# A change to a kernel

A Trainium2 kernel in raw Bass. Each change is traced through the code before it is run; then its result is given, and at the end why.

## The inputs

From the reference program:

~~~python
kernel_name = 'mk_conv_preact_d4_conv_nchw16_02b452'
~~~

The reference program's inputs, by name, type and shape:

~~~text
x: float32 [4, 16, 512, 512]
L0_conv_blk1_w1: float32 [1, 3, 5, 5]
L0_conv_blk1_b1: float32 [1]
L0_conv_blk1_w2: float32 [1, 3, 5, 5]
L0_conv_blk1_b2: float32 [1]
L0_conv_blk1_w3: float32 [1, 3, 5, 5]
L0_conv_blk1_b3: float32 [1]
L0_conv_blk1_a: float32 []
L0_conv_blk1_b: float32 []
L0_conv_blk1_c: float32 []
L0_conv_blk2_w1: float32 [1, 3, 5, 5]
L0_conv_blk2_b1: float32 [1]
L0_conv_blk2_w2: float32 [1, 3, 5, 5]
L0_conv_blk2_b2: float32 [1]
L0_conv_blk2_w3: float32 [1, 3, 5, 5]
L0_conv_blk2_b3: float32 [1]
L0_conv_blk2_a: float32 []
L0_conv_blk2_b: float32 []
L0_conv_blk2_c: float32 []
L1_conv_weight_int8: float32 [16, 16, 3, 3]
L1_conv_scale_weight: float32 [16]
L1_conv_bias: float32 [16]
L3_conv_w_real: float32 [16, 16, 3, 3]
L3_conv_w_imag: float32 [16, 16, 3, 3]
L3_conv_b_real: float32 [16]
L3_conv_b_imag: float32 [16]
~~~

## The kernel

This version passes the check below. Parts that the changes do not touch are left out, as marked.

~~~python
from contextlib import ExitStack
import numpy as np
import concourse.bass as bass
from concourse import mybir
F32 = mybir.dt.float32
F16 = mybir.dt.float16
ALU = mybir.AluOpType
ACT = mybir.ActivationFunctionType
AX = mybir.AxisListType
NB, NC, NH, NW = 4, 16, 512, 512
PAD = 8
PW = NW + 2 * PAD
RW = 2 * PW
DX = [-8, -4, -2, -1, 0, 1, 2, 4, 8]
GS = 32.0
YS = 1024.0
WS = 1024.0
NPIX = 2 * NH * NW
MAGIC = 12582912.0
def split16(a):
    hi = a.astype(np.float16)
    return hi, (a - hi.astype(np.float64)).astype(np.float16)
def constants():
# ... lines 24 to 27 left out
    for var, (start, out0) in enumerate([(0, 0), (56, 64), (NH - 32, NH - 16)]):
# ... lines 29 to 42 left out
    th = 2 * np.pi / NW
    for p in range(128):
        r, ch = p // 16, p % 16
# ... lines 46 to 66 left out
    for pi in range(2):
        for k in range(2):
            win = 2 * (128 * k + np.arange(128)) + pi
# ... lines 70 to 76 left out
    phi = np.zeros((48, 64, 128))
    for o in range(16):
        for r in range(8):
            hh = 8 * np.arange(64) + r
# ... lines 81 to 87 stand in the diff
    h = 128 * np.arange(4)[None, :] + np.arange(128)[:, None]
    hcs = np.zeros((128, 4, 32), np.float32)
    hcs[:, :, 0:3] = np.stack([np.ones((128, 4)), np.cos(th * h), np.sin(th * h)], 2)
# ... lines 91 to 98 left out
class Count:
    def __init__(self, sem):
        self.sem, self.n = sem, 0
    def add(self, inc):
        self.n += inc
        return (self, self.n)
class Queue:
    def __init__(self):
        self.ops, self.seen = [], {}
    def wait(self, *tokens):
        for t in tokens:
            if t is None:
                continue
            count, value = t
            if self.seen.get(id(count), 0) < value:
                self.seen[id(count)] = value
                self.ops.append(lambda e, s=count.sem, v=value: e.wait_ge(s, v))
    def do(self, fn, count=None, inc=1, waits=()):
        self.wait(*waits)
        if count is None:
            self.ops.append(fn)
            return None
        self.ops.append(lambda e: fn(e).then_inc(count.sem, inc))
        return count.add(inc)
# ... lines 123 to 125 left out
def build(nc, a, k, out):
    x = a["x"]
    xs = nc.dram_tensor("xs", (NB, NC // 2, NH, 2, RW), F16).ap()
    ys = nc.dram_tensor("ys", (NB, NC // 2, NH, 2, RW), F16).ap()
    x1 = nc.dram_tensor("x1", (NB, NH, NC, NW), F32).ap()
    x2 = nc.dram_tensor("x2", (NB, NH, NC, NW), F32).ap()
    x3 = nc.dram_tensor("x3", (NB, NH, NC, NW), F32).ap()
    mom = nc.dram_tensor("mom", (NB, 4, 3, NC, NW), F32).ap()
    def dram(t, off, ap):
        return bass.AP(tensor=t.tensor, offset=t.offset + off, ap=ap)
    top = ExitStack()
    with top:
        counts = []
        def count(name):
            counts.append(Count(top.enter_context(nc.semaphore(name))))
            return counts[-1]
        sp, act, dve, pool, pe = (Queue() for _ in range(5))
        queues = {"sp": sp, "act": act, "dve": dve, "pool": pool, "pe": pe}
        ch = {n: count("step_" + n) for n in queues}
        last = [None]
        def step(name, fn):
            last[0] = queues[name].do(fn, ch[name], 16 if name == "sp" else 1, [last[0]])
            return last[0]
        def barrier():
            tokens = [(c, c.n) for c in counts if c.n]
            for q in queues.values():
                q.wait(*tokens)
            last[0] = None
# ... lines 154 to 156 left out
        def sb(ctx, name, shape, dt):
            return ctx.enter_context(nc.sbuf_tensor(name, shape, dt))
        def ps(ctx, name, shape, dt=F32):
            return ctx.enter_context(nc.psum_tensor(name, shape, dt))
        ones = sb(top, "ones", [128, 128], F32)
        pt = sb(top, "pt", [128, 64], F32)
        wc = sb(top, "wc", [128, 2, 2, 3, 9, 32], F16)
        cscale = sb(top, "cscale", [128, 2], F32)
        cbias = sb(top, "cbias", [128, 2], F32)
# ... lines 166 to 199 left out
        def weights0(ctx):
# ... lines 201 to 206 left out
            c2 = sb(ctx, "c2", [128, 16], F32)
            s0 = sb(ctx, "s0", [128, 2, 2], F32)
            tf = sb(ctx, "tf", [128, 3, 9, 32], F32)
# ... lines 210 to 216 stand in the diff
                for d, nm in enumerate("abc"):
                    sp.do(lambda e, d=d, blk=blk, pre=pre: e.dma_start(wd[:, blk, d, :], a[f"{pre}w{d + 1}"].rearrange("a k y x -> (a k y) x")), wl, 16)
                    sp.do(lambda e, d=d, blk=blk, nm=nm, pre=pre: e.dma_start(pv[:, blk, d:d + 1], dram(a[pre + nm], 0, [[0, 128], [1, 1]])), wl, 16)
                    sp.do(lambda e, d=d, blk=blk, pre=pre: e.dma_start(pv[:, blk, 3 + d:4 + d], dram(a[f"{pre}b{d + 1}"], 0, [[0, 128], [1, 1]])), wl, 16)
            sp.do(lambda e: e.dma_start(emb[:, :, :], k["emb"]), wl, 16)
# ... lines 222 to 227 stand in the diff
                        step("dve", lambda e, blk=blk, d=d, to=to, fr=fr, n=n: e.tensor_scalar(
                            we[:, blk, d, to:to + n], wd[:, blk, d, fr:fr + n], pv[0:15, blk, d:d + 1], None, ALU.mult))
            for d in range(3):
                step("pe", lambda e, d=d: e.matmul(p1[0:27, 0:18], emb[:, d, :], we[:, :, d, :], start=d == 0, stop=d == 2))
# ... lines 232 to 242 stand in the diff
            step("pe", lambda e: e.matmul(p1[:, 32:34], ones[0:27, :], c2[0:27, 13:15], start=True, stop=True))
            for blk in range(2):
                inverse(p1[:, 32 + blk:33 + blk], c2, s0[:, blk, :])
                sc = GS if blk == 0 else YS
# ... lines 247 to 249 left out
                dve.wait(t3)
# ... lines 251 to 257 left out
        def weights13(ctx, psum):
# ... lines 259 to 297 left out
            def part0():
                pe.wait(loaded)
                step("pe", lambda e: e.matmul(p1[:, 0:432], rep[:, :], w16[:, :, :].rearrange("p j n -> p (j n)"), start=True, stop=True))
            def part1():
                dve.wait(loaded)
# ... lines 303 to 328 left out
            def part3():
# ... lines 330 to 348 left out
                tt(vm[:, 1], vf[:, :, :], vm[:, 0], ALU.subtract)
                ts(blhs[:, :], blhs[:, :], sv[0:2, 0:1], ALU.mult, GS, ALU.mult)
                ts(sv[:, 1:2], sv[:, 1:2], 1.0 / GS)
# ... lines 352 to 357 stand in the diff
            yield [apart(fn) for fn in (part0, part1, part2, part3)]
        def norm_input(ctx):
            xin = [sb(ctx, f"a_x{i}", [128, 2, 2048], F32) for i in range(2)]
            h = sb(ctx, "a_hl", [128, 8, 2, PW], F16)
            st = sb(ctx, "a_st", [128, 8, 6], F32)
            m = sb(ctx, "a_mv", [128, 1, 2], F32)
            mm = sb(ctx, "a_mr", [128, 2], F32)
            p1 = ps(ctx, "a_p", [128, 512])
            ld = [count(f"a_ld{i}") for i in range(2)]
            sd = count("a_sd")
            a_hi, a_lo, a_bn, a_g, a_pad = (count("a_" + n) for n in ("hi", "lo", "bn", "g", "pad"))
            lo_t, hi_t, g_t, xs_t, tok = {}, {}, {}, {}, {}
            d = f_t[0][:, 0:1]
            def load(i):
                b, g = divmod(i, 8)
                src = x[b, 2 * g:2 * g + 2].rearrange("c (p r) w -> p c (r w)", r=4)
                tok[i] = sp.do(lambda e: e.dma_start(xin[i % 2][:, :, :], src), ld[i % 2], 16, [lo_t.get(i - 2)])
# ... lines 375 to 377 left out
            def v0(i):
                for j in range(8):
                    t = dve.do(lambda e, j=j: e.bn_stats(st[:, j, :], xin[i % 2][:, j // 4, 512 * (j % 4):512 * (j % 4) + 512]), a_bn, 1, [tok[i]])
                last[0] = t
                step("dve", lambda e: e.bn_aggr(m[:, 0, :], st[:, :, :].rearrange("p a b -> p (a b)")))
            def p0(i):
                step("pe", lambda e: e.matmul(p1[:, 0:1], ones[:, :], m[:, :, 0], start=True, stop=True))
            def v1(i):
                step("dve", lambda e: e.tensor_scalar(mm[:, 0:1], p1[:, 0:1], 1.0 / 128, None, ALU.mult))
                step("dve", lambda e: e.tensor_tensor(d, m[:, :, 0], mm[:, 0:1], ALU.subtract))
                step("dve", lambda e: e.scalar_tensor_tensor(d, d, d, m[:, :, 1], ALU.mult, ALU.add))
            def p1_(i):
                step("pe", lambda e: e.matmul(p1[:, 1:2], ones[:, :], d, start=True, stop=True))
            def v2(i):
                step("dve", lambda e: e.tensor_scalar(f_t[1][:, 0:1], p1[:, 1:2], 1.0 / 128, None, ALU.mult))
                root(f_t[1][:, 0:1], rstd[:, 0:1], 1, eps5)
                t = step("dve", lambda e: e.tensor_scalar(mm[:, 1:2], rstd[:, 0:1], GS, None, ALU.mult))
                xv = xin[i % 2][:, :, :].rearrange("p c n -> p (c n)")
                g_t[i] = dve.do(lambda e: e.tensor_scalar(xv, xv, mm[:, 0:1], mm[:, 1:2], ALU.subtract, ALU.mult), a_g, 1, [t])
                last[0] = g_t[i]
            def s2(i):
                xr, (hi, lo) = views(i)
                hi_t[i] = act.do(lambda e: e.activation(hi, xr, ACT.Copy), a_hi, 1, [g_t[i], (sd, sd.n) if sd.n else None])
            def v3(i):
                xr, (hi, lo) = views(i)
                lo_t[i] = dve.do(lambda e: e.tensor_tensor(lo, xr, hi, ALU.subtract), a_lo, 1, [hi_t[i]])
            def s3(i):
                hv = h[:, :, :, :].rearrange("p r l w -> p (r l) w")
                pool.do(lambda e: e.tensor_copy(hv[:, :, 0:PAD], hv[:, :, 2 * PAD:PAD:-1]), a_pad, 1, [lo_t[i]])
                t = pool.do(lambda e: e.tensor_copy(hv[:, :, PAD + NW:PW], hv[:, :, PW - PAD - 2:PW - 2 * PAD - 2:-1]), a_pad, 1)
# ... lines 408 to 577 stand in the diff
            for b in range(NB):
                step("dve", lambda e, b=b: e.tensor_tensor(tmp[:, 8 * b:8 * b + 8], tab[:, 8 * b:8 * b + 8], pt[:, 8:16], ALU.mult))
            return step("dve", lambda e: e.tensor_reduce(dst, tmp[:, 0:32].rearrange("p (b g) -> p b g", g=8), AX.X, ALU.add))
        @phase
        def _(ctx):
# ... lines 583 to 588 left out
            qr = sb(ctx, "d_qr", [128, 4], F32)
            qb = sb(ctx, "d_qb", [128, 4], F32)
            p1 = ps(ctx, "d_p", [128, 512])
            pp = ps(ctx, "d_pp", [128, 4, 512])
            G = 5
            NG = 17
            NXD = 4
            xin = [sb(ctx, f"d_x{i}", [128, G, NW], F32) for i in range(NXD)]
            qt = [sb(ctx, f"d_q{i}", [128, G, NW + 2], F16) for i in range(2)]
            tq = [sb(ctx, f"d_t{i}", [128, NW], F32) for i in range(3)]
            te = [sb(ctx, f"d_e{i}", [128, NW], F32) for i in range(3)]
            st = [sb(ctx, f"d_st{i}", [128, 85, 6], F32) for i in range(2)]
            mv = sb(ctx, "d_mv", [128, 4, 3, 2], F32)
            ld = [count(f"d_ld{i}") for i in range(NXD)]
# ... lines 603 to 632 left out
            NI = NB * NG
            x_t, pe_t, ev_t, q_t, o_t = {}, {}, {}, {}, {}
            agg_t = {}
            def load(i):
                b, g = divmod(i, NG)
                src = dram(x1[b], 6 * G * g * NC * NW, [[NW, 128], [6 * NC * NW, G], [1, NW]])
                return sp.do(lambda e: e.dma_start(xin[i % NXD][:, :, :], src), ld[i % NXD], 16,
                             [(sd[i % NXD], sd[i % NXD].n) if i >= NXD else None, x_t.get(G * (i - NXD + 1) - 1)])
# ... lines 641 to 655 stand in the diff
                pe.wait(q_t[n], ev_t.get(n - 4))
                for dx in range(3):
                    for wl in range(2):
                        pe_t[i] = pe.do(lambda e, dx=dx, wl=wl: e.matmul(
# ... lines 660 to 662 left out
            def add(n):
                i, w_ = divmod(n, G)
                b, g = divmod(i, NG)
                xi, e3, pg = xin[i % NXD], te[n % 3], pp[:, n % 4, :]
                xw = xi[:, w_, :]
# ... lines 668 to 670 left out
                if w_ == G - 1:
                    base = x2[b]
# ... lines 673 to 679 left out
            def measure(n):
                i, w_ = divmod(n, G)
                b, g = divmod(i, NG)
                s, xw = st[b % 2], xin[i % NXD][:, w_, :]
                x_t[n] = dve.do(lambda e: e.bn_stats(s[:, G * g + w_, :], xw), d_bn, 1, [o_t[n], agg_t.get(b - 2)])
                if (g, w_) == (NG - 1, G - 1):
# ... lines 686 to 705 stand in the diff
            w8 = pt[:, 16:24]
            rhs = f_t[0]
            step("dve", lambda e: e.tensor_scalar(own_v[:, :, :], mv[:, :, 0, :], pt[:, 24:25], None, ALU.mult))
# ... lines 709 to 724 left out
            barrier()
        @phase
        def _(ctx):
# ... lines 728 to 737 stand in the diff
            mv3 = sb(ctx, "e_mv", [128, 64, 2], F32)
            pv = ps(ctx, "e_pv", [128, 4, 512])
            po = ps(ctx, "e_po", [128, 3, 512])
            pm = ps(ctx, "e_pm", [128, 512])
            ld = [count(f"e_ld{i}") for i in range(NXE)]
            sd = [count(f"e_sd{i}") for i in range(NXE)]
            ms = [count(f"e_ms{i}") for i in range(2)]
            e_g, e_hi, e_lo, e_pv, e_vh, e_vl, e_po, e_x, e_bn, e_pm, e_mo = (
                count("e_" + n) for n in ("g", "hi", "lo", "pv", "vh", "vl", "po", "xx", "bn", "pm", "mo"))
            step("sp", lambda e: e.dma_start(band[:, :], k["band"]))
            step("sp", lambda e: e.dma_start(hcs[:, :, :], k["hcs"]))
            step("dve", lambda e: e.scalar_tensor_tensor(nb[:, :], mean[:, 0:32], -1.0, rstd[:, 0:32], ALU.mult, ALU.mult))
            for q_ in (pe, act):
# ... lines 751 to 757 stand in the diff
                return sp.do(lambda e: e.dma_start(xin[i % NXE][:, :, :], src), ld[i % NXE], 16,
                             [(sd[i % NXE], sd[i % NXE].n) if i >= NXE else None, bn_t.get(i - NXE)])
            def cols(j):
                return max(0, 128 * j - 8), min(512, 128 * j + 136)
            tok = {z: load(z) for z in range(4)}
# ... lines 763 to 770 left out
            def first(i):
                h, v = hl[i % 3], vl[i % 2]
                for wb in range(4):
                    n = 4 * i + wb
                    pg = pv[:, n % 4, :]
                    pe.wait(lo_t[i], pv_t.get(n - 4))
                    for hb in range(4):
                        c0, c1 = cols(hb)
                        for l in range(2):
                            t = pe.do(lambda e, pg=pg, hb=hb, l=l, wb=wb, c0=c0, c1=c1: e.matmul(
                                pg[:, c0:c1], h[:, l, hb, 128 * wb:128 * wb + 128], band[:, c0 - 128 * hb + 8:c1 - 128 * hb + 8],
                                start=(hb == 0 and l == 0), stop=(hb == 3 and l == 1), skip_group_check=True),
                                e_pv if (hb, l) == (3, 1) else None)
                    if wb == 3:
# ... lines 785 to 790 stand in the diff
            def second(i):
                b, c = divmod(i, NC)
                xi, v, s = xin[i % NXE], vl[i % 2], st[i % 2]
# ... lines 794 to 800 stand in the diff
                            t = pe.do(lambda e, pg=pg, hb=hb, l=l, wb=wb, c0=c0, c1=c1: e.matmul(
                                pg[:, c0:c1], v[:, l, wb, 128 * hb:128 * hb + 128], band[:, c0 - 128 * wb + 8:c1 - 128 * wb + 8],
                                start=(wb == 0 and l == 0), stop=(wb == 3 and l == 1), skip_group_check=True),
                                e_po if (wb, l) == (3, 1) else None)
# ... lines 805 to 811 left out
            def third(i):
                b, c = divmod(i, NC)
                xi = xin[i % NXE]
                pe.wait(x_t[4 * i + 3], mo_t.get(i - 1))
# ... lines 816 to 821 left out
                dst = dram(x3, (b * NH * NC + c) * NW, [[NC * NW, 128], [128 * NC * NW, 4], [1, NW]])
# ... lines 823 to 838 left out
            barrier()
# ... lines 840 to 851 left out
            barrier()
        @phase
        def _(ctx):
            fm = sb(ctx, "f_m", [128, 2, 4], F32)
            fr = sb(ctx, "f_r", [128, 2, 4], F32)
            one = sb(ctx, "f_one", [128, 1], F32)
            NXF = 10
            xin = [sb(ctx, f"f_x{i}", [128, NW], F32) for i in range(NXF)]
# ... lines 860 to 864 left out
            mt = [sb(ctx, f"f_mt{i}", [128, 2, 6, 128], F16) for i in range(2)]
            mw = [sb(ctx, f"f_mw{i}", [128, 2, 96], F32) for i in range(2)]
            mwh = [sb(ctx, f"f_mwh{i}", [128, 2, 96], F16) for i in range(2)]
            kk = [sb(ctx, f"f_kk{i}", [128, 18], F32) for i in range(2)]
# ... lines 869 to 875 stand in the diff
            kp = ps(ctx, "f_kp", [128, 512])
# ... lines 877 to 882 stand in the diff
            dve.wait(fc_t)
            step("dve", lambda e: e.memset(one[:, :], 1.0))
            step("dve", lambda e: e.tensor_scalar(ci[:, :, :, :], cs[:, :, :, :], sv[:, 1:2], None, ALU.mult))
# ... lines 886 to 890 left out
            for q_ in (dve, pe, act, pool):
                q_.wait(ready)
            items = [("sum", b, 0) for b in range(NB)] + [("row", b, ht) for ht in range(64) for b in range(NB)]
            NI = len(items)
            hl_free, gT_free, qh_free, tp_free, qp_free, kp_free, g_t, hi_t = ({} for _ in range(8))
            k_t, y_t, t_t, p_t, add_t, o_t = ({} for _ in range(6))
            lo_t, gT_t, ql_t, mt_t, mt_free, e_t, mw_free = ({} for _ in range(7))
            def load(i):
                kind, b, ht = items[i]
                if kind == "sum":
                    src = dram(mom[b], 0, [[NW, 48], [48 * NW, 4], [1, NW]])
                    return sp.do(lambda e: e.dma_start(sx[:, b, :, :], src), sl[b], 16)
                src = dram(x3[b], 128 * ht * NW, [[NW, 128], [1, NW]])
                return sp.do(lambda e: e.dma_start(xin[i % NXF][:, :], src), ld[i % NXF], 16,
                             [(sd[i % NXF], sd[i % NXF].n) if sd[i % NXF].n else None])
            tok = {}
# ... lines 907 to 944 left out
            def turn(i):
# ... lines 946 to 948 left out
                pe.wait(lo_t[i], tp_free.get(i - 2))
# ... lines 950 to 956 left out
            def hilbert(i):
                n = rows_of(i)
                T, qq = gT[i % 2], qh[i % 3]
                pe.wait(gT_t[i], qp_free.get(i - 1))
# ... lines 961 to 971 left out
            def mix(i):
# ... lines 973 to 979 left out
                pe.wait(ql_t[i], lo_t[i], mt_t[ht] if kind == "row" else None, kp_free.get(i - 1))
# ... lines 981 to 1003 left out
                    return t
                extra = []
# ... lines 1006 to 1012 stand in the diff
                pe.wait(t_t.get(i - 1))
                tc = product(1, 2, 3)
# ... lines 1015 to 1019 left out
                for z in range(2):
                    y_t[i] = act.do(lambda e, z=z: e.activation(a0[0:n, z], P[0:n, 0, 256 * z:256 * z + 256], ACT.Identity,
                                                                bias=k_[0:n, 16 + z:17 + z], scale=inv), f_y0_, 1, [t0, k_t[i], o_t.get(i - 2)])
                p_t[i] = (tc, ts_)
            def waves(i):
                kind, b, ht = items[i]
# ... lines 1026 to 1036 left out
            def finish(i):
                kind, b, ht = items[i]
                n = rows_of(i)
                a0, a1, xi = y0[i % 2], t1[i % 2], xin[i % NXF]
# ... lines 1041 to 1049 stand in the diff
                          sd[i % NXF], 16, [t])
                o_t[i] = t
            for z in range(NB + 5):
                tok[z] = load(z)
# ... lines 1054 to 1075 left out
            barrier()
        blk = top.enter_context(nc.Block())
# ... lines 1078 to 1108 left out
~~~

## The check

Each version is built for the chip and then run in the instruction-level simulator with its race detector on. The run must end, and the outputs must be finite and agree with the reference within bounds. A version can fail by a data race, a semaphore race, a deadlock, NaN or inf, wrong values, a read of memory that it has not written, or a refusal by the build. The simulator fills memory that was never written with NaN and refuses most reads of bytes that still belong to an earlier tile.

## Change 1, to the kernel above

~~~diff
--- before.py
+++ after.py
@@ -81,7 +81,8 @@
             phi[o, :, r * 16 + o] = -16
             phi[16 + o, :, r * 16 + o] = -16 * np.cos(th * hh)
             phi[32 + o, :, r * 16 + o] = -16 * np.sin(th * hh)
-    c["phi"] = np.stack(split16(phi), 1)
+    hi, lo = split16(phi)
+    c["phi"] = np.concatenate([hi, hi, lo[16:48]])
     c["id16"] = np.eye(128, dtype=np.float16)
     c["id32"] = np.eye(128, dtype=np.float32)
     c["band"] = (np.abs(np.arange(144)[None, :] - 8 - np.arange(128)[:, None]) <= 8).astype(np.float16)
@@ -210,7 +211,6 @@
             p1 = ps(ctx, "p1", [128, 512])
             p3 = ps(ctx, "p3", [128, 3, 2, 512])
             wl = count("w0_ld")
-            step("dve", lambda e: e.memset(ones[:, :], 1.0))
             step("dve", lambda e: e.memset(we[:, :, :, :], 0.0))
             for blk in range(2):
                 pre = f"L0_conv_blk{blk + 1}_"
@@ -222,6 +222,7 @@
             loaded = sp.do(lambda e: e.dma_start(sel[:, :, :, :], k["sel"]), wl, 16)
             yield
             dve.wait(loaded)
+            pe.wait(loaded)
             for blk in range(2):
                 for d, runs in enumerate([[(2, 0, 5)], [(1, 0, 2), (4, 2, 1), (6, 3, 2)], [(0, 0, 2), (4, 2, 1), (7, 3, 2)]]):
                     for to, fr, n in runs:
@@ -232,11 +233,13 @@
             step("dve", lambda e: e.tensor_copy(cc[:, :, :].rearrange("p b d -> p (b d)"), p1[0:27, 0:18]))
             ready = last[0]
             for var in range(3):
+                yield
                 for col in range(32):
                     t3 = pe.do(lambda e, var=var, col=col: e.matmul(
                         p3[:, var, col // 16, 18 * (col % 16):18 * (col % 16) + 18], sel[:, var, col, :],
                         cc[:, :, :].rearrange("p b d -> p (b d)"), start=True, stop=True),
                         ch["pe"] if (var, col) == (2, 31) else None, 1, [ready])
+            yield t3
             for blk in range(2):
                 step("dve", lambda e, blk=blk: e.tensor_tensor(c2[0:27, 4:13], cc[:, blk, :], cc[:, blk, :], ALU.mult))
                 step("dve", lambda e, blk=blk: e.tensor_reduce(c2[0:27, 13 + blk:14 + blk], c2[0:27, 4:13], AX.X, ALU.add))
@@ -352,6 +355,7 @@
             def apart(fn):
                 def run():
                     other, last[0] = last[0], chain[0]
+                    pe.wait(other)
                     fn()
                     chain[0], last[0] = last[0], other
                 return run
@@ -408,170 +412,199 @@
                 b, g = divmod(i, 8)
                 dst = xs[b, g].rearrange("(p r) c w -> p (r c w)", r=4)
                 xs_t[i] = sp.do(lambda e: e.dma_start(dst, h[:, :, :, :].rearrange("p r l w -> p (r l w)")), sd, 16, [t])
-            return xs_t, ((v0, p0), (v1, p1_), (v2, s2), (v3, s3)), load, p1
+            return xs_t, ((v0, p0), (v1, p1_), (v2, s2), (v3, s3)), load, p1, xin, lo_t
         x1min = sb(top, "x1min", [128, 64], F32)
         x1max = sb(top, "x1max", [128, 64], F32)
         mv1 = sb(top, "mv1", [128, 32, 2], F32)
-        def block(blk, src, xs_t=None, stages=None, load_x=None, parts=None):
-            with ExitStack() as ctx:
-                n_ = f"c{blk}_"
-                win = [sb(ctx, f"{n_}w{i}", [128, 16, RW], F16) for i in range(3)]
-                tt_ = [sb(ctx, f"{n_}t{i}", [128, 512], F32) for i in range(3)]
-                ld = [count(f"{n_}ld{i}") for i in range(3)]
-                sd = [count(f"{n_}sd{i}") for i in range(2)]
-                c_pe, c_act, c_hi, c_lo, c_pad = (count(n_ + n) for n in ("pe", "act", "hi", "lo", "pad"))
-                pp = ps(ctx, n_ + "p", [128, 4, 512])
-                if blk == 0:
-                    yt = [sb(ctx, f"{n_}y{i}", [128, 4, 2, PW], F16) for i in range(2)]
-                    for z in (0, 1, 2, 3):
-                        stages[z][0](1), stages[z][1](1)
-                    load_x(3)
-                    for z in (0, 1):
-                        stages[z][0](2), stages[z][1](2)
-                else:
-                    xt = [sb(ctx, f"{n_}x{i}", [128, 4, 512], F32) for i in range(2)]
-                    xd = [count(f"{n_}xd{i}") for i in range(2)]
-                    st = sb(ctx, n_ + "st", [128, 8, 6], F32)
-                NU = NB * 16
-                pe_t, ev_t, out_t = {}, {}, {}
-                agg = [None]
-                def load(u):
-                    b, pq = divmod(u, 16)
-                    p, half = divmod(pq, 2)
-                    buf, c = win[u % 3], ld[u % 3]
-                    waits = [pe_t.get(u - 3)]
-                    if blk == 0:
-                        waits += [xs_t[8 * b + g] for g in range(max(0, p - 1), min(8, p + 2))]
-                    for j in range(4):
-                        chn = 2 * p - 1 + j
-                        chn = 1 if chn < 0 else (NC - 2 if chn >= NC else chn)
-                        base = src[b, chn // 2, :, chn % 2, :]
-                        one = (0, 0) if half == 0 else (NH - 32, 15)
-                        r0, k0 = (8, 1) if half == 0 else (16 * 16 - 8, 0)
-                        dst = buf[32 * j:32 * j + 32, :, :]
-                        sp.do(lambda e, dst=dst, base=base, r0=r0, k0=k0: e.dma_start(
-                            dst[:, k0:k0 + 15, :], dram(base, 2 * r0 * RW, [[2 * RW, 32], [32 * RW, 15], [1, RW]])), c, 16, waits)
-                        t = sp.do(lambda e, dst=dst, base=base, one=one: e.dma_start(
-                            dst[:, one[1], :], dram(base, 2 * one[0] * RW, [[2 * RW, 32], [1, RW]])), c, 16)
-                    return t
-                def rows(t, u, j, m, row, chan):
-                    b, pq = divmod(u, 16)
-                    p, half = divmod(pq, 2)
-                    return dram(t, b * NC * NH * NW + (2 * p + m) * chan + (256 * half + 16 * j) * row,
-                                [[row, 16], [64 * row, 4], [1, NW]])
-                tok = {0: load(0), 1: load(1)}
-                for u in range(NU):
-                    if blk == 1 and u + 2 < NU:
-                        tok[u + 2] = load(u + 2)
-                    half = u % 2
-                    nxt = (u + 1) // 2 + 2
-                    buf = win[u % 3]
-                    if blk == 1:
-                        xw = xt[u % 2]
-                        for j, m in ((j, m) for j in range(4) for m in range(2)):
-                            xtok = sp.do(lambda e, xw=xw, u=u, j=j, m=m: e.dma_start(
-                                xw[32 * j + m:32 * j + 32:2, :, :], rows(x, u, j, m, NW, NH * NW)), xd[u % 2], 16,
-                                [(sd[u % 2], sd[u % 2].n) if u >= 2 else None])
-                    for g in range(4):
-                        n = 4 * u + g
-                        pg = pp[:, n % 4, :]
-                        between = ()
-                        if blk == 0 and nxt < 8 * NB and g // 2 == half:
-                            between = stages[(g + 2) % 4]
-                            between[0](nxt)
-                        if blk == 0 and u in (1, 3) and g < 2:
-                            between = (None, parts[u - 1 + g])
-                            if g == 1:
-                                between[1]()
-                        pe.wait(tok[u], ev_t.get(n - 4))
-                        for di, dx in enumerate(DX):
-                            for ps_i, (wl, xl) in enumerate(((0, 0), (0, 1), (1, 0))):
-                                for j in range(4):
-                                    bk = 4 * g + j
-                                    var = 0 if (half, bk) == (0, 0) else (2 if (half, bk) == (1, 15) else 1)
-                                    op = (lambda e, pg=pg, j=j, wl=wl, xl=xl, var=var, di=di, dx=dx, ps_i=ps_i, bk=bk, buf=buf: e.matmul(
-                                        pg[32 * j:32 * j + 32, :], wc[:, blk, wl, var, di, :],
-                                        buf[:, bk, xl * PW + PAD + dx:xl * PW + PAD + dx + NW],
-                                        start=(di == 0 and ps_i == 0), stop=(di == 8 and ps_i == 2), tile_position=(0, 32 * j)))
-                                    fin = di == 8 and ps_i == 2 and j == 3
-                                    t = pe.do(op, c_pe if fin else None)
-                        if g == 3:
-                            pe_t[u] = t
-                        if between and between[0]:
-                            between[1](nxt)
-                        elif between and g == 0:
-                            between[1]()
-                        tl = tt_[n % 3]
-                        ev_t[n] = act.do(lambda e, tl=tl, pg=pg: e.activation(
-                            tl[:, :], pg, ACT.Tanh, bias=cbias[:, blk:blk + 1], scale=cscale[:, blk:blk + 1]), c_act, 1,
-                            [t, out_t.get(n - 3)])
-                        if blk == 0:
-                            y = yt[u % 2]
-                            hi, lo = y[:, g, 0, PAD:PAD + NW], y[:, g, 1, PAD:PAD + NW]
-                            th = dve.do(lambda e, hi=hi, tl=tl: e.tensor_scalar(hi, tl[:, :], YS, None, ALU.mult), c_hi, 1,
-                                        [ev_t[n], (sd[u % 2], sd[u % 2].n) if u >= 2 and g == 0 else None])
-                            out_t[n] = dve.do(lambda e, hi=hi, lo=lo, tl=tl: e.scalar_tensor_tensor(
-                                lo, tl[:, :], YS, hi, ALU.mult, ALU.subtract), c_lo, 1, [th])
-                        else:
-                            xg = xw[:, g, :]
-                            out_t[n] = dve.do(lambda e, xg=xg, tl=tl: e.tensor_tensor(xg, tl[:, :], xg, ALU.add), c_lo, 1, [ev_t[n], xtok])
-                            bt = dve.do(lambda e, xg=xg, g=g, half=half: e.bn_stats(st[:, 4 * half + g, :], xg), c_hi, 1, [out_t[n], agg[0]])
-                    if blk == 0:
-                        yv = y[:, :, :, :].rearrange("p r l w -> p (r l) w")
-                        pool.do(lambda e, hv=yv: e.tensor_copy(hv[:, :, 0:PAD], hv[:, :, 2 * PAD:PAD:-1]), c_pad, 1, [out_t[4 * u + 3]])
-                        pt_ = pool.do(lambda e, hv=yv: e.tensor_copy(hv[:, :, PAD + NW:PW], hv[:, :, PW - PAD - 2:PW - 2 * PAD - 2:-1]), c_pad, 1)
-                        b, pq = divmod(u, 16)
-                        yd = ys[b, pq // 2].rearrange("(q g j v) m w -> q j (v m) g w", q=2, g=4, j=4)[half]
-                        for j in range(4):
-                            sp.do(lambda e, y=y, yd=yd, j=j: e.dma_start(
-                                yd[j], y[32 * j:32 * j + 32].rearrange("p r l w -> p r (l w)")),
-                                sd[u % 2], 16, [pt_])
-                        if u + 2 < NU:
-                            tok[u + 2] = load(u + 2)
-                        if half == 0 and nxt + 2 < 8 * NB:
-                            load_x(nxt + 2)
-                    else:
-                        xa = xw[:, :, :].rearrange("p g w -> p (g w)")
-                        dve.do(lambda e, xa=xa, u=u: e.tensor_reduce(x1max[:, u:u + 1], xa, AX.X, ALU.max), c_hi, 1, [bt])
-                        dve.do(lambda e, xa=xa, u=u: e.tensor_reduce(x1min[:, u:u + 1], xa, AX.X, ALU.min), c_hi, 1, [bt])
-                        if half == 1:
-                            agg[0] = dve.do(lambda e, u=u: e.bn_aggr(mv1[:, u // 2, :], st[:, :, :].rearrange("p a b -> p (a b)")), c_hi, 1, [bt])
-                        for j, m in ((j, m) for j in range(4) for m in range(2)):
-                            sp.do(lambda e, xw=xw, u=u, j=j, m=m: e.dma_start(
-                                rows(x1, u, j, m, NC * NW, NW), xw[32 * j + m:32 * j + 32:2, :, :]), sd[u % 2], 16, [out_t[4 * u + 3]])
-                barrier()
         with ExitStack() as ctx:
-            xs_t, stages, load_x, psum = norm_input(ctx)
+            xs_t, stages, load_x, psum, xa, lo_t = norm_input(ctx)
             w13 = weights13(ctx, psum)
             next(w13)
+            NU = NB * 16
+            tt_ = [sb(ctx, f"c_t{i}", [128, 512], F32) for i in range(3)]
+            yt = [sb(ctx, f"c_y{i}", [128, 4, 2, PW], F16) for i in range(2)]
+            st = sb(ctx, "c_st", [128, 8, 6], F32)
+            ld = [count(f"c_ld{i}") for i in range(3)]
+            sd = [[count(f"c{k}_sd{i}") for i in range(2)] for k in range(2)]
+            xd = [count(f"c_xd{i}") for i in range(2)]
+            c_pe, c_act, c_hi, c_lo, c_pad = (count("c_" + n) for n in ("pe", "act", "hi", "lo", "pad"))
+            pe_t, ev_t, out_t, ys_t, tok, xtok, mm_t = {}, {}, {}, {}, {}, {}, {}
+            agg = [None]
+            dve.do(lambda e: e.memset(ones[:, :], 1.0))
             with ExitStack() as inner:
                 w0 = weights0(inner)
-                next(w0)
+                cell = [None]
+                def more():
+                    other, last[0] = last[0], cell[0]
+                    t = next(w0, None)
+                    cell[0], last[0] = last[0], other
+                    return t
                 load_x(0)
+                more()
                 load_x(1)
                 parts = next(w13)
-                next(w0)
-                for z in stages:
-                    z[0](0), z[1](0)
+                (v0, p0), (v1, p1), (v2, s2), (v3, s3) = stages
+                v0(0), p0(0), v1(0), p1(0)
+                more()
+                v2(0), s2(0)
+                more()
+                v3(0), s3(0)
                 load_x(2)
-                last[0] = None
-                drained = [(c, c.n) for c in ch.values() if c.n]
-                for q_ in (sp, act, pe, dve, pool):
-                    q_.wait(*drained)
-            block(0, xs, xs_t, stages, load_x, parts)
-        block(1, ys)
+                v0(1), p0(1), v1(1)
+                more()
+                p1(1), v2(1), s2(1)
+                sel_free = more()
+                v3(1), s3(1)
+                load_x(3)
+                v0(2), p0(2), v1(2), p1(2)
+                more()
+                drained = cell[0]
+            win = [sb(ctx, f"c_w{i}", [128, 16, RW], F16) for i in range(3)]
+            pp = ps(ctx, "c_p", [128, 4, 512])
+            def place(u):
+                blk, r = divmod(u, NU)
+                b, pq = divmod(r, 16)
+                return blk, b, pq // 2, pq % 2
+            def load(u):
+                blk, b, p, half = place(u)
+                src = ys if blk else xs
+                buf, c = win[u % 3], ld[u % 3]
+                near = range(max(0, p - 1), min(8, p + 2))
+                waits = [pe_t.get(u - 3)]
+                if blk:
+                    waits += [ys_t[16 * b + 2 * g + q] for g in near for q in range(2)]
+                else:
+                    waits += [xs_t[8 * b + g] for g in near]
+                if u < 3:
+                    waits += [sel_free if u == 0 else drained]
+                for j in range(4):
+                    chn = 2 * p - 1 + j
+                    chn = 1 if chn < 0 else (NC - 2 if chn >= NC else chn)
+                    base = src[b, chn // 2, :, chn % 2, :]
+                    one = (0, 0) if half == 0 else (NH - 32, 15)
+                    r0, k0 = (8, 1) if half == 0 else (16 * 16 - 8, 0)
+                    dst = buf[32 * j:32 * j + 32, :, :]
+                    sp.do(lambda e, dst=dst, base=base, r0=r0, k0=k0: e.dma_start(
+                        dst[:, k0:k0 + 15, :], dram(base, 2 * r0 * RW, [[2 * RW, 32], [32 * RW, 15], [1, RW]])), c, 16, waits)
+                    tok[u] = sp.do(lambda e, dst=dst, base=base, one=one: e.dma_start(
+                        dst[:, one[1], :], dram(base, 2 * one[0] * RW, [[2 * RW, 32], [1, RW]])), c, 16)
+            def rows(t, u, j, m, row, chan):
+                blk, b, p, half = place(u)
+                return dram(t, b * NC * NH * NW + (2 * p + m) * chan + (256 * half + 16 * j) * row,
+                            [[row, 16], [64 * row, 4], [1, NW]])
+            def xwin(u):
+                return xa[u % 2][:, 0, :].rearrange("p (g w) -> p g w", w=NW)
+            def load_res(u):
+                s = sd[1][u % 2]
+                waits = [mm_t.get(u - 2), (s, s.n) if s.n else lo_t[8 * NB - 2 + u % 2]]
+                for j, m in ((j, m) for j in range(4) for m in range(2)):
+                    xtok[u] = sp.do(lambda e, j=j, m=m: e.dma_start(
+                        xwin(u)[32 * j + m:32 * j + 32:2, :, :], rows(x, u, j, m, NW, NH * NW)), xd[u % 2], 16, waits)
+            def products(u, g):
+                blk, b, p, half = place(u)
+                n = 4 * u + g
+                pg, buf = pp[:, n % 4, :], win[u % 3]
+                pe.wait(tok[u], ev_t.get(n - 4))
+                for di, dx in enumerate(DX):
+                    for z, (wl, xl) in enumerate(((0, 0), (0, 1), (1, 0))):
+                        for j in range(4):
+                            bk = 4 * g + j
+                            var = 0 if (half, bk) == (0, 0) else (2 if (half, bk) == (1, 15) else 1)
+                            fin = (di, z, j) == (8, 2, 3)
+                            t = pe.do(lambda e, j=j, wl=wl, xl=xl, var=var, di=di, dx=dx, z=z, bk=bk: e.matmul(
+                                pg[32 * j:32 * j + 32, :], wc[:, blk, wl, var, di, :],
+                                buf[:, bk, xl * PW + PAD + dx:xl * PW + PAD + dx + NW],
+                                start=(di == 0 and z == 0), stop=(di == 8 and z == 2), tile_position=(0, 32 * j)),
+                                c_pe if fin else None)
+                if g == 3:
+                    pe_t[u] = t
+                tl = tt_[n % 3]
+                ev_t[n] = act.do(lambda e: e.activation(
+                    tl[:, :], pg, ACT.Tanh, bias=cbias[:, blk:blk + 1], scale=cscale[:, blk:blk + 1]), c_act, 1,
+                    [t, out_t.get(n - 3)])
+            def halves(u, g):
+                n, s = 4 * u + g, sd[0][u % 2]
+                y, tl = yt[u % 2], tt_[n % 3]
+                hi, lo = y[:, g, 0, PAD:PAD + NW], y[:, g, 1, PAD:PAD + NW]
+                th = dve.do(lambda e: e.tensor_scalar(hi, tl[:, :], YS, None, ALU.mult), c_hi, 1,
+                            [ev_t[n], (s, s.n) if u >= 2 and g == 0 else None])
+                out_t[n] = dve.do(lambda e: e.scalar_tensor_tensor(lo, tl[:, :], YS, hi, ALU.mult, ALU.subtract), c_lo, 1, [th])
+            def send_y(u):
+                blk, b, p, half = place(u)
+                y = yt[u % 2]
+                hv = y[:, :, :, :].rearrange("p r l w -> p (r l) w")
+                pool.do(lambda e: e.tensor_copy(hv[:, :, 0:PAD], hv[:, :, 2 * PAD:PAD:-1]), c_pad, 1, [out_t[4 * u + 3]])
+                t = pool.do(lambda e: e.tensor_copy(hv[:, :, PAD + NW:PW], hv[:, :, PW - PAD - 2:PW - 2 * PAD - 2:-1]), c_pad, 1)
+                yd = ys[b, p].rearrange("(q g j v) m w -> q j (v m) g w", q=2, g=4, j=4)[half]
+                for j in range(4):
+                    ys_t[u] = sp.do(lambda e, j=j: e.dma_start(yd[j], y[32 * j:32 * j + 32].rearrange("p r l w -> p r (l w)")),
+                                    sd[0][u % 2], 16, [t])
+            def total(u, g):
+                blk, b, p, half = place(u)
+                n, xw, tl = 4 * u + g, xwin(u), tt_[(4 * u + g) % 3]
+                out_t[n] = dve.do(lambda e: e.tensor_tensor(xw[:, g, :], tl[:, :], xw[:, g, :], ALU.add), c_lo, 1, [ev_t[n], xtok[u]])
+                return dve.do(lambda e: e.bn_stats(st[:, 4 * half + g, :], xw[:, g, :]), c_hi, 1, [out_t[n], agg[0]])
+            def send_x1(u, t):
+                blk, b, p, half = place(u)
+                r, xw = u - NU, xwin(u)
+                flat = xw.rearrange("p g w -> p (g w)")
+                dve.do(lambda e: e.tensor_reduce(x1max[:, r:r + 1], flat, AX.X, ALU.max), c_hi, 1, [t])
+                mm_t[u] = dve.do(lambda e: e.tensor_reduce(x1min[:, r:r + 1], flat, AX.X, ALU.min), c_hi, 1, [t])
+                if half == 1:
+                    agg[0] = dve.do(lambda e: e.bn_aggr(mv1[:, r // 2, :], st[:, :, :].rearrange("p a b -> p (a b)")), c_hi, 1, [t])
+                for j, m in ((j, m) for j in range(4) for m in range(2)):
+                    sp.do(lambda e, j=j, m=m: e.dma_start(
+                        rows(x1, u, j, m, NC * NW, NW), xw[32 * j + m:32 * j + 32:2, :, :]), sd[1][u % 2], 16,
+                        [out_t[4 * u + 3]])
+            load(0)
+            load(1)
+            pe.wait(drained)
+            act.wait(drained)
+            for u in range(2 * NU):
+                blk, b, p, half = place(u)
+                nxt = (u + 1) // 2 + 2
+                if blk and u + 2 < 2 * NU:
+                    load(u + 2)
+                for g in range(4):
+                    between = ()
+                    if nxt < 8 * NB and g // 2 == half:
+                        between = stages[(g + 2) % 4]
+                        between[0](nxt)
+                    if (u, g) == (2, 3):
+                        parts[1]()
+                    if (u, g) == (4, 3):
+                        parts[3]()
+                    products(u, g)
+                    if between:
+                        between[1](nxt)
+                    if (u, g) == (2, 2):
+                        parts[0]()
+                    if (u, g) == (3, 1):
+                        parts[2]()
+                    t = (total if blk else halves)(u, g)
+                if blk:
+                    send_x1(u, t)
+                else:
+                    send_y(u)
+                if NU <= u + 1 < 2 * NU:
+                    load_res(u + 1)
+                if not blk:
+                    load(u + 2)
+                if half == 0 and nxt + 2 < 8 * NB:
+                    load_x(nxt + 2)
+            barrier()
         chs = sb(top, "f_chs", [128, 2, 64], F32)
         cs = sb(top, "f_cs", [128, 2, 2, 256], F32)
         ci = sb(top, "f_ci", [128, 2, 2, 256], F32)
         hil = sb(top, "f_hil", [128, 2, 2, 2, 260], F16)
-        phi = sb(top, "f_phi", [48, 2, 64, 128], F16)
+        phi = sb(top, "f_phi", [128, 64, 128], F16)
         id16 = sb(top, "f_id", [128, 128], F16)
         bmov = sb(top, "f_bm", [2, 512], F32)
         fc = count("f_const")
         fc_t = sp.do(lambda e: e.dma_start(chs[:, :, :], k["chs"]), fc, 16)
         fc_t = sp.do(lambda e: e.dma_start(cs[:, :, :, :], dram(k["cs"], 0, [[0, 128], [1, 1024]])), fc, 16)
         fc_t = sp.do(lambda e: e.dma_start(hil[:, :, :, :, :], k["hil"]), fc, 16)
-        fc_t = sp.do(lambda e: e.dma_start(phi[:, :, :, :], k["phi"]), fc, 16)
+        fc_t = sp.do(lambda e: e.dma_start(phi[:, :, :], k["phi"]), fc, 16)
         fc_t = sp.do(lambda e: e.dma_start(id16[:, :], k["id16"]), fc, 16)
         fc_t = sp.do(lambda e: e.dma_start(bmov[:, :], k["bmov"].rearrange("a b c -> a (b c)")), fc, 16)
         def own(dst, tab, tmp):
@@ -641,15 +674,22 @@
             tok = {0: load(0), 1: load(1)}
             for q_ in (dve, pe, act, pool):
                 q_.wait(ready)
-            def quantise(n):
+            def scale_in(n):
                 i, w_ = divmod(n, G)
                 b = i // NG
-                t3, xw, qw = tq[n % 3], xin[i % NXD][:, w_, :], qt[i % 2][:, w_, 1:NW + 1]
-                t = act.do(lambda e: e.activation(t3[:, :], xw, ACT.Identity, bias=qb[:, b:b + 1], scale=qr[:, b:b + 1]),
-                           d_n, 1, [tok[i], q_t.get(n - 3)])
-                t = dve.do(lambda e: e.tensor_scalar(t3[:, :], t3[:, :], MAGIC, MAGIC + 127.0, ALU.add, ALU.min), d_q, 1, [t])
+                t3, xw, w = tq[n % 3], xin[i % NXD][:, w_, :], [tok[i], q_t.get(n - 3)]
+                if w_ == 2:
+                    n_t[n] = dve.do(lambda e: e.tensor_scalar(t3[:, :], xw, qr[:, b:b + 1], qb[:, b:b + 1], ALU.mult, ALU.add), d_q, 1, w)
+                else:
+                    n_t[n] = act.do(lambda e: e.activation(t3[:, :], xw, ACT.Identity, bias=qb[:, b:b + 1], scale=qr[:, b:b + 1]), d_n, 1, w)
+            def whole(n):
+                t3 = tq[n % 3]
+                r_t[n] = dve.do(lambda e: e.tensor_scalar(t3[:, :], t3[:, :], MAGIC, MAGIC + 127.0, ALU.add, ALU.min), d_q, 1, [n_t[n]])
+            def clip(n):
+                i, w_ = divmod(n, G)
+                t3, qw = tq[n % 3], qt[i % 2][:, w_, 1:NW + 1]
                 q_t[n] = dve.do(lambda e: e.tensor_scalar(qw, t3[:, :], MAGIC - 127.0, -MAGIC, ALU.max, ALU.add), d_q, 1,
-                                [t, pe_t.get(i - 2)])
+                                [r_t[n], pe_t.get(i - 2)])
             def convolve(n):
                 i, w_ = divmod(n, G)
                 qi, pg = qt[i % 2], pp[:, n % 4, :]
@@ -686,20 +726,23 @@
                     for z, (s0, s1) in enumerate(((0, 85), (0, 1), (84, 85))):
                         agg_t[b] = dve.do(lambda e, z=z, s0=s0, s1=s1: e.bn_aggr(
                             mv[:, b, z, :], s[:, s0:s1, :].rearrange("p a b -> p (a b)")), d_bn, 1, [x_t[n]])
-            c_t = {}
+            c_t, n_t, r_t = {}, {}, {}
             NT = G * NI
-            quantise(0)
-            for n in range(NT + 4):
-                if n + 1 < NT:
-                    quantise(n + 1)
-                if n < NT:
+            for n in range(-2, NT + 4):
+                if 0 <= n + 2 < NT:
+                    scale_in(n + 2)
+                if 0 <= n + 1 < NT:
+                    whole(n + 1)
+                if n >= 4:
+                    measure(n - 4)
+                if 0 <= n + 1 < NT:
+                    clip(n + 1)
+                if 0 <= n < NT:
                     convolve(n)
                 if 2 <= n < NT + 2:
                     add(n - 2)
-                if n >= 4:
-                    measure(n - 4)
                 i, w_ = divmod(n, G)
-                if w_ == 1 and i + 2 < NI:
+                if n >= 0 and w_ == 1 and i + 2 < NI:
                     tok[i + 2] = load(i + 2)
             barrier()
             own_v = sb(ctx, "d_own", [128, 4, 2], F32)
@@ -728,10 +771,11 @@
             band = sb(ctx, "e_band", [128, 144], F16)
             hcs = sb(ctx, "e_hcs", [128, 4, 32], F32)
             nb = sb(ctx, "e_nb", [128, 32], F32)
-            NXE = 6
+            NXE = 8
             xin = [sb(ctx, f"e_x{i}", [128, 4, NW], F32) for i in range(NXE)]
             gt = [sb(ctx, f"e_g{i}", [128, 4, NW], F32) for i in range(2)]
             hl = [sb(ctx, f"e_hl{i}", [128, 2, 4, NW], F16) for i in range(3)]
+            v0 = [sb(ctx, f"e_v0{i}", [128, NW], F32) for i in range(2)]
             vl = [sb(ctx, f"e_vl{i}", [128, 2, 4, NW], F16) for i in range(2)]
             st = [sb(ctx, f"e_st{i}", [128, 4, 6], F32) for i in range(2)]
             mo = [sb(ctx, f"e_mo{i}", [128, NW], F32) for i in range(2)]
@@ -751,7 +795,7 @@
                 q_.wait(last[0])
             NI = NB * NC
             lo_t, v_t, vlo_t, po_t, x_t, bn_t, pm_t, mo_t = ({} for _ in range(8))
-            pv_t = {}
+            pv_t, vlo0_t = {}, {}
             def load(i):
                 b, c = divmod(i, NC)
                 src = dram(x2, (b * NH * NC + c) * NW, [[NC * NW, 128], [128 * NC * NW, 4], [1, NW]])
@@ -785,6 +829,12 @@
                         v_t[i] = t
                     t1 = act.do(lambda e, pg=pg, wb=wb: e.activation(v[:, 0, wb, :], pg, ACT.Copy, scale=1.0 / 17), e_vh, 1,
                                 [t, po_t.get(i - 2)])
+                    if wb == 0:
+                        pv_t[n] = act.do(lambda e, pg=pg: e.activation(v0[i % 2][:, :], pg, ACT.Copy, scale=1.0 / 17), e_vh, 1,
+                                         [vlo0_t.get(i - 2)])
+                        vlo0_t[i] = pool.do(lambda e: e.tensor_tensor(v[:, 1, 0, :], v0[i % 2][:, :], v[:, 0, 0, :], ALU.subtract),
+                                            e_lo, 1, [pv_t[n]])
+                        continue
                     pv_t[n] = dve.do(lambda e, pg=pg, wb=wb: e.scalar_tensor_tensor(
                         v[:, 1, wb, :], pg, 1.0 / 17, v[:, 0, wb, :], ALU.mult, ALU.subtract), e_vl, 1, [t1])
                 vlo_t[i] = pv_t[4 * i + 3]
@@ -794,7 +844,7 @@
                 for hb in range(4):
                     n = 4 * i + hb
                     pg = po[:, n % 3, :]
-                    pe.wait(vlo_t[i], x_t.get(n - 3))
+                    pe.wait(vlo_t[i], vlo0_t[i], x_t.get(n - 3))
                     for wb in range(4):
                         c0, c1 = cols(wb)
                         for l in range(2):
@@ -869,7 +919,8 @@
             y0 = [sb(ctx, f"f_y0{i}", [128, 2, 256], F32) for i in range(2)]
             t1 = [sb(ctx, f"f_t1{i}", [128, 2, 256], F32) for i in range(2)]
             t2 = [sb(ctx, f"f_t2{i}", [128, 2, 256], F32) for i in range(2)]
-            et = sb(ctx, "f_et", [48, 4, 2, 512], F16)
+            et = sb(ctx, "f_et", [48, NB, 512], F16)
+            es = sb(ctx, "f_es", [128, NB, 512], F16)
             tp = ps(ctx, "f_tp", [128, 2, 1024], F16)
             qp = ps(ctx, "f_qp", [128, 2, 512])
             P = ps(ctx, "f_P", [128, 3, 512])
@@ -877,6 +928,7 @@
             ld = [count(f"f_ld{i}") for i in range(NXF)]
             sd = [count(f"f_sd{i}") for i in range(NXF)]
             sl = [count(f"f_sl{b}") for b in range(NB)]
+            se = [count(f"f_se{b}") for b in range(NB)]
             f_g, f_hi, f_lo, f_tp_, f_gt, f_qp_, f_qh_, f_ql, f_pe, f_kp_, f_k, f_y0_, f_tt, f_add, f_o, f_w, f_mt_ = (
                 count("f_" + n) for n in ("cg", "chi", "clo", "ctp", "cgt", "cqp", "cqh", "cql", "cpe", "ckp", "ck",
                                           "cy0", "ct", "cadd", "co", "cw", "cmt"))
@@ -1006,7 +1058,7 @@
                 pe.wait(y_t.get(i - 1))
                 if kind == "row":
                     pe.wait(e_t[b])
-                    extra = [(phi[:, wl, ht, :], et[:, b, l, :]) for l, wl in passes]
+                    extra = [(phi[:, ht, :], es[:, b, :])]
                     if ht == 0:
                         extra.append((blhs[:, :], bmov[:, :]))
                 t0 = product(0, 0, 1, extra)
@@ -1041,9 +1093,10 @@
                 if kind == "sum":
                     t = dve.do(lambda e: e.tensor_tensor(a0[0:n], a0[0:n], a1[0:n], ALU.add), f_o, 1, [add_t[i], y_t[i]])
                     av = a0[0:n].rearrange("p a i -> p (a i)")
-                    t = dve.do(lambda e: e.tensor_scalar(et[:, b, 0, :], av, 1.0 / 16, None, ALU.mult), f_o, 1, [t])
-                    t = dve.do(lambda e: e.scalar_tensor_tensor(et[:, b, 1, :], av, 1.0 / 16, et[:, b, 0, :], ALU.mult, ALU.subtract), f_o, 1, [t])
-                    e_t[b] = t
+                    t = dve.do(lambda e: e.tensor_scalar(es[0:48, b, :], av, 1.0 / 16, None, ALU.mult), f_o, 1, [t])
+                    t = dve.do(lambda e: e.scalar_tensor_tensor(et[:, b, :], av, 1.0 / 16, es[0:48, b, :], ALU.mult, ALU.subtract), f_o, 1, [t])
+                    sp.do(lambda e: e.dma_start(es[48:96, b, :], et[:, b, :]), se[b], 16, [t])
+                    e_t[b] = sp.do(lambda e: e.dma_start(es[96:128, b, :], es[16:48, b, :]), se[b], 16)
                 else:
                     t = dve.do(lambda e: e.tensor_tensor(par(xi[:, :]), a1[:, :, :], a0[:, :, :], ALU.add), f_o, 1, [add_t[i]])
                     sp.do(lambda e: e.dma_start(dram(out, b * NC * NH * NW + 8 * ht * NW, [[NW, 8], [NH * NW, 16], [1, NW]]), xi[:, :]),
~~~

### Trace

1. Hunks in order.
- `constants`: `phi` becomes `[hi, hi, lo[16:48]]`, 128 x 64 x 128.
- `weights0`: the `ones` memset is removed; `pe.wait(loaded)` and four new `yield`s are added.
- `apart`: adds `pe.wait(other)`.
- `norm_input` also returns `xin`, `lo_t`.
- `block` is replaced by one loop of 128 units: `win`, `tt_`, `yt`, `st`, `pp`, counts `c_*`, residual windows inside `xa`. A new `dve.do(... memset(ones ...))` stands before `inner`. One barrier goes.
- `phi` tile becomes [128, 64, 128].
- Phase d: `quantise` is split into `scale_in`, `whole`, `clip`; loop from -2.
- Phase e: `NXE = 8`, tiles `v0`, pool subtract on `e_lo`, `vlo0_t`.
- Phase f: `et` reshaped, new `es`, counts `se`, two SBUF-to-SBUF DMAs, one extra product.

2. `ones`: who writes it, and what orders the readers? Before, `step("dve", memset(ones))` incremented `step_dve` and became `last[0]`, so every later `step` was chained behind it. Now it is `dve.do(lambda e: e.memset(ones[:, :], 1.0))` with `count=None`: `self.ops.append(fn)`, no `then_inc`, no token, `last[0]` untouched.
The DVE queue then holds: memset `ones`; memset `we` from the first `more()` (a `step` on the `cell` chain, whose `cell[0]` is None, so no wait); whatever `next(w13)` traces (lines left out); eight `bn_stats` waiting on `tok[0]`; `bn_aggr` waiting on `a_bn` = 8.
The first printed reader is `p0(0)`: `matmul(p1[:, 0:1], ones[:, :], m[:, :, 0])`, which waits on the `step_dve` value of `bn_aggr`. No semaphore belongs to the memset itself. The question is whether the completion of a later DVE instruction covers it. The Trainium skill, "PSUM — Partial Sum Buffer", calls the VectorE queue strict FIFO, and "VectorE: DVE Perf Modes" says the next op, unless it is one that is not held, does not start until the pipe of the previous one has emptied, while warning that this drain is no visibility fence for the directly following op; one intervening DVE op removed the stale read. Here at least nine DVE instructions lie between the memset and the `bn_aggr` whose increment PE awaits. The read is ordered through that increment on an in-order engine. The kernel uses the same form for PE (`c_pe if fin else None`), where completion in order is stated outright; for DVE the support is weaker, so a residual risk of a reported race stays.

3. `weights0` as a generator. `more()` 1 runs to the old `yield`; 2 runs the scaling, three matmuls, the `cc` copy and stops at var 0; 3 runs var 0; 4 runs var 1; 5 runs var 2 and yields `t3`, which is `sel_free`; 6 runs the rest. Six calls stand in the diff, and the count fits.
`t3` increments `ch["pe"]` through `pe.do`; `Count.add` follows queue order, so PE values stay consistent. `sel` reads are covered by `pe.wait(loaded)`, the full `wl` total. The tail starts with a DVE step waiting on `cell[0]` = `ready`. `p1[:, 32:34]` follows the DVE read of `p1[0:27, 0:18]` by the chain.
Two chains now interleave: do they share scratch? `v1` writes `d = f_t[0][:, 0:1]`, `v2` uses `f_t[1]`, `rstd`. `more()` 6 calls `inverse(p1[...], c2, s0)`, which takes its own `c2` as argument while `d` of item 2 has just been read by `p1(2)`. The body of `inverse` is left out.

4. Aliasing after `inner` closes. `win[0..2]` (16 x 1056 x 2 = 33792 bytes each) and `pp` take the freed space. `load(0)` waits `sel_free`; `load(1)`, `load(2)` wait `drained`. Is `win[0]` over tiles still in use in the tail (`c2`, `s0`, `tf`, `cc`)? `sel` is indexed [partition, 3, 32, 128 columns], 12288 elements, 49152 bytes in fp32, which would cover `win[0]` if allocated first. The allocation lines 201 to 206 are left out. PSUM: `a_p` 1 bank plus `p1` 1 and `p3` 6 make 8; afterwards 1 + 4. `pp` lies over `p1`/`p3`; `pe.wait(drained)` and `act.wait(drained)` precede its first use and the reads of `wc`, `cscale`, `cbias`.

5. Stage schedule. u=0: nxt=2, g=0,1 run stages 2,3 of item 2. u=1: nxt=3, g=2,3 run stages 0,1 of item 3. u=2: nxt=3, stages 2,3. `load_x(4)` at u=0 waits `lo_t[2]`, traced at g=1. u=58: nxt=31 finishes; `load_x` stops at 31 (u=54). `load(u+2)` at the end of u needs `xs_t[8b+p+1]`: u=0 loads unit 2, p=1, needs item 2, done; u=2 loads unit 4, needs item 3, done. `xs_t[i]` tokens on the single `sd`: `s2` waits the full `sd.n` before the next `h` write, so one store is in flight.
`parts` use bank `a_p`. `parts[0]` at (2,2): `last[0]` is `g_t[3]`, and `pe.wait(other)` puts the 432-column write behind `v2(3)`. `parts[1]` at (2,3) reads it on DVE; `p0(4)` at (3,2) writes column 0, waiting on `bn_aggr`, a `step_dve` value above those of part 1. `parts[2]` at (3,1) precedes `p0(4)` on PE; its reader `parts[3]` comes at (4,3), after `p0(4)`, `p1_(4)` wrote columns 0 and 1. The columns of part 2 are left out. `parts[3]` against `p0(5)` at (5,2) closes by the `step_dve` value again.

6. Crossing into block 1. At the end of u=62, `load(64)` needs `ys_t[0..3]`; u=63 loads 65. Old tokens on `sd[0][*]`: SP has already waited higher values? `load(64)` asks `ys_t[0]` = 64 on `c0_sd0`. Could the increments of unit 2 meet it? `halves(2, 0)` waits `(s, s.n)` = 64 before writing `yt[0]`, so unit 2's stores start only after the value 64 is complete. Each multiple of 64 is unambiguous. `ld[u % 3]`: reissue waits `pe_t[u-3]`, behind `tok[u-3]`. `load_res(64)` waits `lo_t[30]`, 65 waits `lo_t[31]`, matching `xa[0]`, `xa[1]`; `load_res(66)` waits `mm_t[64]` and `sd[1][0]` = 128. `mm_t` is the later `c_hi` value, covering the max reduce and `bn_stats`. `st` rewriting waits `agg[0]`. `tt_` reuse waits `out_t[n-3]` in both blocks.

7. Phase d. At n=-2 `scale_in(0)`; n=-1 `scale_in(1)`, `whole(0)`, `clip(0)`. `scale_in(n+2)` waits `q_t[n-1]`, traced at n-2. `scale_in(5)` at n=3 needs `tok[1]`; `scale_in(10)` at n=8 needs `tok[2]`, loaded at n=1. `load(4)` at n=11 takes `x_t[4]`, traced at n=8. `measure(n-4)` needs `o_t[n-4]` from trip n-2. The DVE variant increments `d_q`, kept DVE-only, with two fp32 pointer scalars. `clip` waits `pe_t[i-2]`, which exists by then.

8. Phase e. The second ACT read of `pg` follows `t1`, which waited for PE; the pool op waits `pv_t[n]`, a higher `e_vh` value than `t1`, and all its operands are SBUF. `v[:, 1, 0]` overwrite is behind `po_t[i-2]` through `t1`. `v0` reuse waits `vlo0_t[i-2]`. Is `e_lo` shared across engines? The producer of `lo_t` is in lines 763 to 770, left out; were it not pool, two engines would count on one semaphore. Growth is 20 KiB over about 110 KiB.

9. Phase f. `es` rows: 0:48 hi, 48:96 lo, 96:128 hi of rows 16:48; `phi` rows: hi, hi, lo[16:48]. Terms hi·hi, hi·lo, lo·hi; `lo[0:16]` is zero since -16 is exact. The second DMA follows the SP wait on `t`; `e_t[b]` = 32 covers both. `et` and `es[0:48]` start at partition 0.

10. Forecast. No fault certain on every schedule appears in the printed lines. The riskiest new access is the PE read of `ones`, whose memset carries no count; it is closed only by the `step_dve` increment of `bn_aggr` in `v0(0)`. Next come `load(0)` waiting on `sel_free` and the use of `e_lo` by pool. Any failure would most likely be a data race; a pass is expected.

Verdict before the run: it passes the check (chance of passing: 64 in 100).

### Result

The version passed the check.

## Why change 1 passed

A near version failed with a data race:

~~~text
PsumBankConflict: PSUM bank conflict (core 0): PE WRITE(a_p) and the earlier DVE READ(a_p) both use PSUM bank 0, partitions 0-31, and nothing orders them: the earlier instruction is DVE instruction #141 and engine PE is only synchronized with DVE instructions through #138.
Prior Instruction I-13904 : DVE TensorScalarPtr wait:S[step_pe]>=13 out=[dt.float32@f_t1_set:[[64, 128], [1, 1]]] in=[dt.float32@a_p_set+1:[[512, 128], [1, 1]], 0.0078125] op0=AluOpType.mult reverse0=False op1=AluOpType.bypass reverse1=False apply_transpose=False is_tensor_scalar_addr=False is_scalar_tensor_tensor=False is_tensor_tensor_scan=False negate_second_output=False  update:S[step_dve]++1
[cut]
~~~

From that version to this one:

~~~diff
--- before.py
+++ after.py
@@ -356,4 +356,5 @@
                 def run():
                     other, last[0] = last[0], chain[0]
+                    pe.wait(other)
                     fn()
                     chain[0], last[0] = last[0], other
~~~

The exposed place is the one PSUM bank `a_p`. The change moves the `weights13` parts, which share it with the norm stages but run on their own `chain`. The rule is in the message and in the Trainium skill, "PSUM — Partial Sum Buffer": two engines on one bank and quadrant must be ordered by a semaphore, whatever the columns.

The message's prior instruction is the first step of `v2`: it reads `p1[:, 1:2]`, scales by 1.0/128 = 0.0078125 and writes `f_t1`. Counting printed PE steps, `step_pe` 13 is the `p1_` matmul of item 3, so the read is likely `v2(3)` at (2,0). The writer is not named; likely it is the `p1[:, 0:432]` matmul of `parts[0]` at (2,2).

Without the added line, `apart` swaps `last[0]` for `chain[0]`, so that matmul ignores the norm chain. The other printed waits of PE there, `tok[2]`, `ev_t[6]` and `loaded`, name work issued before `v2(3)`. `pe.wait(other)` makes PE wait for `g_t[3]`, issued on DVE after the read.

Before the change `apart` lacked this line too. There `parts[0]` ran at u=1, g=0, behind `ev_t[0]`, which ACT issued after `s2(2)` had waited for `g_t[2]`; that likely ordered it. Behaviour on the chip: not run.

The trace in hindsight. Step 5 decided it, tying `pe.wait(other)` to `g_t[3]` and the 432-column write behind `v2(3)`. Step 10 ranked the `ones` read as riskiest and left this access out, though it is the one a run shows failing.

Step 1 is false in "four new `yield`s are added": two lines are added, reached four times (three in the `var` loop, then `yield t3`).

Steps 3 (`inverse`), 4 (`sel` in fp32, placement of `win[0]`), 5 (columns of part 2) and 8 (producer on `e_lo`) rested on left-out lines or a guess. The pass shows only that none of these, nor the uncounted `ones` memset, led to a fault in the simulator.

To carry over. When a change moves PE work that runs on its own wait chain but shares a PSUM bank with another chain, find for each moved matmul the wait that covers the last DVE or ACT access to that bank, other columns included. A wait that covered it indirectly at the old position may not cover it at the new one.
